# Splitting the per-batch attention (k^T v) matmuls over two PSUM banks by row tile, with a reordered a_diag layout and a moved wait

A Trainium2 kernel in raw Bass, reviewed for correctness before it was run.

## The reference

~~~python
import numpy as np
import jax
import jax.numpy as jnp
def _softmax(x, axis=-1):
    return jax.nn.softmax(x, axis=axis)
def _gelu(x):
    return jax.nn.gelu(x, approximate=True)
def _silu(x):
    return jax.nn.silu(x)
def _sigmoid(x):
    return jax.nn.sigmoid(x)
def _layernorm(x, axis=-1, eps=1e-05):
    m = jnp.mean(x, axis=axis, keepdims=True)
    v = jnp.var(x, axis=axis, keepdims=True)
    return (x - m) / jnp.sqrt(v + eps)
def _scatter_add(tgt, idx, src, axis=0):
    return tgt.at[idx].add(src)
def _segment_sum(src, seg, n):
    return jax.ops.segment_sum(src, seg, n)
kernel_name = 'mk_cond_seq_d1_seqx_r4_234aa5'
def setup_inputs(seed: int=0):
    np.random.seed(seed)
    _w = jnp.asarray
    def _rec_inputs():
        import jax
        import jax.numpy as jnp
        _rk = jax.random.key(seed)
        x = -0.0003929 + 0.9999 * jax.random.normal(jax.random.fold_in(_rk, 1), (32, 64, 256), jnp.float32)
        _lenS = 64 - jax.random.randint(jax.random.fold_in(_rk, 7), (32,), 0, max(1, 64 // 4) + 1, jnp.int32)
        _lenS2 = 64 - jax.random.randint(jax.random.fold_in(_rk, 8), (32,), 0, max(1, 64 // 4) + 1, jnp.int32)
        cond_2048 = 0.00782532 + 1.00527 * jax.random.normal(jax.random.fold_in(_rk, 11), (32, 512), jnp.float32)
        _validS = jnp.arange(64)[None, :] < _lenS[:, None]
        _validS2 = jnp.arange(64)[None, :] < _lenS2[:, None]
        _causal = jnp.tril(jnp.ones((64, 64), dtype=bool))
        mask_BxS_ik0 = jnp.where(jnp.broadcast_to(_validS[:, :], (32, 64)), 0, 1).astype(jnp.int32)
        return (x, cond_2048, mask_BxS_ik0)
    x, cond_2048, mask_BxS_ik0 = _rec_inputs()
    def _L0_cond_setup():
        import jax, jax.numpy as jnp
        import numpy as np
        H = 16
        LN_EPS = 1e-05
        def _layernorm(x, scale, bias):
            mu = jnp.mean(x, axis=-1, keepdims=True)
            var = jnp.var(x, axis=-1, keepdims=True)
            return (x - mu) * jax.lax.rsqrt(var + LN_EPS) * scale + bias
        key = jax.random.key(seed)
        ks = jax.random.split(key, 8)
        B, T, D, E = (4, 1024, 256, 512)
        s = 0.02
        return {'x': jax.random.normal(ks[0], (B, T, D), jnp.float32), 'emb': jax.random.normal(ks[1], (B, E), jnp.float32), 'src_mask': jax.random.randint(ks[2], (B, T), 0, 2).astype(jnp.int32), 'norm_scale': jnp.ones((D,), jnp.float32), 'norm_bias': jnp.zeros((D,), jnp.float32), 'Wq': jax.random.normal(ks[3], (D, D), jnp.float32) * s, 'bq': jnp.zeros((D,), jnp.float32), 'Wk': jax.random.normal(ks[4], (D, D), jnp.float32) * s, 'bk': jnp.zeros((D,), jnp.float32), 'Wv': jax.random.normal(ks[5], (D, D), jnp.float32) * s, 'bv': jnp.zeros((D,), jnp.float32), 'film_emb_W': jax.random.normal(ks[6], (E, 2 * D), jnp.float32) * s, 'film_emb_b': jnp.zeros((2 * D,), jnp.float32), 'film_norm_scale': jnp.ones((D,), jnp.float32), 'film_norm_bias': jnp.zeros((D,), jnp.float32), 'film_out_W': jax.random.normal(ks[7], (D, D), jnp.float32) * s, 'film_out_b': jnp.zeros((D,), jnp.float32)}
    _L0_cond_all = _L0_cond_setup()
    _L0_cond_in = {k: v for k, v in _L0_cond_all.items() if k in ('norm_scale', 'norm_bias', 'Wq', 'bq', 'Wk', 'bk', 'Wv', 'bv', 'film_emb_W', 'film_emb_b', 'film_norm_scale', 'film_norm_bias', 'film_out_W', 'film_out_b')}
    del _L0_cond_all
    return {'x': x, 'cond_2048': cond_2048, 'mask_BxS_ik0': mask_BxS_ik0, 'L0_cond_norm_scale': _L0_cond_in['norm_scale'], 'L0_cond_norm_bias': _L0_cond_in['norm_bias'], 'L0_cond_Wq': _L0_cond_in['Wq'], 'L0_cond_bq': _L0_cond_in['bq'], 'L0_cond_Wk': _L0_cond_in['Wk'], 'L0_cond_bk': _L0_cond_in['bk'], 'L0_cond_Wv': _L0_cond_in['Wv'], 'L0_cond_bv': _L0_cond_in['bv'], 'L0_cond_film_emb_W': _L0_cond_in['film_emb_W'], 'L0_cond_film_emb_b': _L0_cond_in['film_emb_b'], 'L0_cond_film_norm_scale': _L0_cond_in['film_norm_scale'], 'L0_cond_film_norm_bias': _L0_cond_in['film_norm_bias'], 'L0_cond_film_out_W': _L0_cond_in['film_out_W'], 'L0_cond_film_out_b': _L0_cond_in['film_out_b']}
def reference(x, cond_2048, mask_BxS_ik0, L0_cond_norm_scale, L0_cond_norm_bias, L0_cond_Wq, L0_cond_bq, L0_cond_Wk, L0_cond_bk, L0_cond_Wv, L0_cond_bv, L0_cond_film_emb_W, L0_cond_film_emb_b, L0_cond_film_norm_scale, L0_cond_film_norm_bias, L0_cond_film_out_W, L0_cond_film_out_b):
    import jax
    import jax.numpy as jnp
    def _L0_cond_ref(x, emb, src_mask, norm_scale, norm_bias, Wq, bq, Wk, bk, Wv, bv, film_emb_W, film_emb_b, film_norm_scale, film_norm_bias, film_out_W, film_out_b):
        import jax, jax.numpy as jnp
        import numpy as np
        H = 16
        LN_EPS = 1e-05
        def _layernorm(x, scale, bias):
            mu = jnp.mean(x, axis=-1, keepdims=True)
            var = jnp.var(x, axis=-1, keepdims=True)
            return (x - mu) * jax.lax.rsqrt(var + LN_EPS) * scale + bias
        B, T, D = x.shape
        dh = D // H
        xn = _layernorm(x, norm_scale, norm_bias)
        q = xn @ Wq + bq
        k = xn @ Wk + bk
        v = xn @ Wv + bv
        mask = (src_mask == 1)[:, :, None]
        k = jnp.where(mask, -jnp.inf, k)
        v = jnp.where(mask, 0.0, v)
        q = q.reshape(B, T, H, dh).transpose(0, 2, 1, 3)
        k = k.reshape(B, T, H, dh).transpose(0, 2, 1, 3)
        v = v.reshape(B, T, H, dh).transpose(0, 2, 1, 3)
        q = jax.nn.softmax(q, axis=-1)
        k = jax.nn.softmax(k, axis=2)
        attn = jnp.einsum('bhse,bhsd->bhed', k, v)
        y = jnp.einsum('bhtd,bhed->bhte', q, attn)
        y = y.transpose(0, 2, 1, 3).reshape(B, T, D)
        emb_out = jax.nn.silu(emb) @ film_emb_W + film_emb_b
        scale, shift = jnp.split(emb_out, 2, axis=-1)
        h = _layernorm(y, film_norm_scale, film_norm_bias) * (1.0 + scale[:, None, :]) + shift[:, None, :]
        h = jax.nn.silu(h) @ film_out_W + film_out_b
        return x + h
    x = _L0_cond_ref(x, cond_2048, mask_BxS_ik0, L0_cond_norm_scale, L0_cond_norm_bias, L0_cond_Wq, L0_cond_bq, L0_cond_Wk, L0_cond_bk, L0_cond_Wv, L0_cond_bv, L0_cond_film_emb_W, L0_cond_film_emb_b, L0_cond_film_norm_scale, L0_cond_film_norm_bias, L0_cond_film_out_W, L0_cond_film_out_b)
    return x
_drawn_inputs = setup_inputs
def setup_inputs(seed=0):
    import zlib
    import numpy as np
    out = dict(_drawn_inputs(seed))
    spreads = {'L0_cond_norm_scale': (1.0, 0.6),
     'L0_cond_norm_bias': (0.0, 0.1),
     'L0_cond_bq': (0.0, 0.336),
     'L0_cond_bk': (0.0, 0.8),
     'L0_cond_bv': (0.0, 0.1),
     'L0_cond_film_emb_b': (0.0, 0.279),
     'L0_cond_film_norm_scale': (1.0, 0.2),
     'L0_cond_film_norm_bias': (0.0, 0.43),
     'L0_cond_film_out_b': (0.0, 0.1)}
    factors = {}
    for name, (base, spread) in spreads.items():
        noise = np.random.default_rng([zlib.crc32(name.encode()), seed]).standard_normal(out[name].shape)
        drawn = base * np.exp(spread * noise) if base else spread * noise
        out[name] = jnp.asarray(drawn.astype(out[name].dtype))
    for name, factor in factors.items():
        out[name] = (out[name] * factor).astype(out[name].dtype)
    return out
~~~

## The kernel before

This version failed with a data race:

~~~text
PsumBankConflict: PSUM bank conflict (core 0): PE WRITE(ps6) and the earlier PE WRITE(ps6) both use PSUM bank 6, partitions 0-31, and nothing orders them: the earlier instruction is PE instruction #95 and engine PE is only synchronized with PE instructions through #83. PSUM collision: two Tensor Engine matmuls from different row tiles (stationary operands at SBUF partitions 0 and 64, tiling mode 64x32) write the same PSUM bank quadrant (partitions 0-31 and 0-31) without ordering. The PE array runs different row tiles of one tiling mode concurrently; on trn2 this is NRT error 1004 (PSUM_COLLISION) at 4 or more fp32 columns per matmul and silently wrong sums at 1-2 columns. Order the two with a semaphore wait, or put them on different banks. (neuron-cc's scheduler fences such pairs, in a pass concourse does not run; Tile serializes the accesses to each PSUM bank.)
Prior Instruction I-1281 :  PE Matmult out=[dt.float32@ps6_set+32:[[512, 32], [1, 32]]] in=[dt.float32@qk_t0_set+384:[[1024, 64], [1, 32]], dt.float32@v0_set+128:[[512, 64], [1, 32]]] start_tensor_calc=True stop_tensor_calc=True tile_size=(64, 32) tile_position=(0, 0) 
Current Instruction I-1285 :  PE Matmult out=[dt.float32@ps6_set+64:[[512, 32], [1, 32]]] in=[dt.float32@qk_t0_set+65792:[[1024, 64], [1, 32]], dt.float32@v0_set+32768:[[512, 64], [1, 32]]] start_tensor_calc=True stop_tensor_calc=True tile_size=(64, 32) tile_position=(64, 0) 
~~~

~~~python
from contextlib import ExitStack
import concourse.bass as bass
from concourse import mybir
F32 = mybir.dt.float32
F32R = mybir.dt.float32r
I32 = mybir.dt.int32
ALU = mybir.AluOpType
ACT = mybir.ActivationFunctionType
X = mybir.AxisListType.X
P = 128
EPS = 1e-5
MASKED = -1e30
MASKED_EXP = -3e38
class Unit:
    def __init__(self, pair, side):
        self.pair, self.side = pair, side
    def back(self, n):
        return Unit(self.pair + (self.side - n) // 2, (self.side - n) % 2)
    def times(self, n, plus=0):
        return self.pair * (2 * n) + (self.side * n + plus)
    def within(self, units):
        return not isinstance(self.pair, int) or 0 <= self.times(1) < units
def wait(engine, semaphore, value):
    if not isinstance(value, int) or value > 0:
        engine.wait_ge(semaphore, value)
def build(nc, x, cond, mask, norm_scale, norm_bias, wq, bq, wk, bk, wv, bv, film_w, film_b,
          film_scale, film_bias, out_w, out_b, consts, out):
    B, T, D = x.shape
    E = cond.shape[1]
    HEAD = 16
    H = D // HEAD
    KD = D // P
    KE = E // P
    TILES = 2
    UT = TILES * P
    UNITS = B * T // UT
    UB = UT // T
    TB = P // T
    PAIR = 2 * HEAD
    G = P // PAIR
    V0, K0, O0 = D, 2 * D, 3 * D
    ROWS = PAIR + 1
    STEPS = UNITS + 3
    LOOP = (4, UNITS - 2)
    assert KD == 2 and UB == 4 and P % T == 0 and H * HEAD == D
    x_u = x.rearrange("b t d -> (b t) d").rearrange("(u j p) d -> p u j d", j=TILES, p=P)
    out_u = out.rearrange("b t d -> (b t) d").rearrange("(u j p) d -> p u j d", j=TILES, p=P)
    with ExitStack() as ctx:
        def sb(name, shape, dt=F32):
            return ctx.enter_context(nc.sbuf_tensor(name, shape, dt))
        def sem(name):
            return ctx.enter_context(nc.semaphore(name))
        def bank(name):
            return ctx.enter_context(nc.psum_tensor(name, [P, 512], F32))
        const = sb("const", [P, P + PAIR + P // HEAD])
        ident = const[:, 0:P]
        head_mask = const[:, P:P + PAIR]
        head_ones = const[:, P + PAIR:P + PAIR + P // HEAD]
        w_raw = sb("w_raw", [P, KD, 4 * D])
        w_hi = sb("w_hi", [P, KD, 4 * D], F32R)
        w_lo = sb("w_lo", [P, KD, 4 * D], F32R)
        w_full = sb("w_full", [P, KD, 4 * D])
        VECS = 6 * KD
        vec_rows = sb("vec_rows", [VECS, P])
        cols = sb("cols", [P, VECS])
        n_scale, n_bias, f_scale, f_bias = (cols[:, i * KD:(i + 1) * KD] for i in range(4))
        emb_b = cols[:, 4 * KD:6 * KD]
        emb_b1 = sb("emb_b1", [P, 2 * KD])
        nb_wide = sb("nb_wide", [P, KD, ROWS])
        b_raw = sb("b_raw", [ROWS, 4 * D])
        b_full = sb("b_full", [ROWS, 4 * D])
        b_rows = sb("b_rows", [ROWS, 4 * D], F32R)
        one_rows = sb("one_rows", [ROWS, P], F32R)
        kt_rows = sb("kt_rows", [65, D], F32R)
        tok_rows = sb("tok_rows", [65, B * T], F32R)
        mask_raw = sb("mask_raw", [65, B * T], I32)
        film_raw = sb("film_raw", [P, KE, 2 * D])
        cond_s = sb("cond_s", [B, E])
        cond_t = sb("cond_t", [B, E])
        cond_silu = sb("cond_silu", [B, E])
        condT = sb("condT", [P, KE, B])
        film_1 = sb("film_1", [P, KD, B])
        film_2 = sb("film_2", [P, KD, B])
        film_g = sb("film_g", [P, KD, B])
        film_s = sb("film_s", [P, KD, B])
        power = sb("power", [P, TILES])
        def two(name, shape, dt=F32):
            return [sb(f"{name}{i}", shape, dt) for i in range(2)]
        xa = two("xa", [P, TILES, D])
        xr = two("xr", [P, TILES, D])
        bn = two("bn", [P, TILES, 6])
        mv = two("mv", [P, TILES, 2])
        var_e = two("var_e", [P, TILES])
        neg_mu = two("neg_mu", [P, TILES])
        rstd = two("rstd", [P, TILES])
        shift = two("shift", [P, TILES])
        z = two("z", [P, TILES, D])
        z_hi = two("z_hi", [P, KD, UT], F32R)
        z_lo = two("z_lo", [P, KD, UT], F32R)
        k_max = two("k_max", [P, KD * UB])
        k_sum = two("k_sum", [P, KD * UB])
        k_rec = two("k_rec", [P, KD * UB])
        k_exp = two("k_exp", [P, KD, UT])
        k_soft = two("k_soft", [P, KD, UT])
        q_max = two("q_max", [P, TILES, H])
        q_sub = two("q_sub", [P, TILES, D])
        q_exp = two("q_exp", [P, TILES, D])
        v = two("v", [P, TILES, D])
        qk_t = two("qk_t", [P, TILES, 2, KD, P])
        a_diag = two("a_diag", [P, UB, KD, P])
        q_rec = two("q_rec", [P, TILES, H])
        y = two("y", [P, TILES, D])
        bn2 = two("bn2", [P, TILES, 6])
        mv2 = two("mv2", [P, TILES, 2])
        var_e2 = two("var_e2", [P, TILES])
        neg_mu2 = two("neg_mu2", [P, TILES])
        rstd2 = two("rstd2", [P, TILES])
        shift2 = two("shift2", [P, TILES])
        yn = two("yn", [P, TILES, D])
        hp = two("hp", [P, KD, UT])
        th = two("th", [P, KD, UT])
        h2 = two("h2", [P, KD, UT])
        h_hi = two("h_hi", [P, KD, UT], F32R)
        h_lo = two("h_lo", [P, KD, UT], F32R)
        res = two("res", [P, TILES, D])
        ps_z, ps_k, ps_qv0, ps_qv1, ps_t0, ps_t1, ps_a, ps_y = [bank(f"ps{i}") for i in range(8)]
        ps_qv = [ps_qv0, ps_qv1]
        ps_t = [ps_t0, ps_t1]
        ps_h = ps_t
        ps_o = ps_y
        A_COLS = UB * KD * PAIR
        a_ps = ps_a[:, 0:A_COLS].rearrange("p (b k c) -> p b k c", b=UB, k=KD)
        den_ps = ps_a[:, A_COLS:A_COLS + TILES * H].rearrange("p (j h) -> p j h", j=TILES)
        s_vec, s_vecps = sem("s_vec"), sem("s_vecps")
        s_const, s_cols, s_wk, s_w, s_brow, s_wo, s_mask, s_cond, s_film = map(
            sem, ["s_const", "s_cols", "s_wk", "s_w", "s_brow", "s_wo", "s_mask", "s_cond", "s_film"])
        s_zeros, s_power, s_full, s_split, s_nbw, s_brps, s_bfull, s_brdy, s_krows, s_maskrow = map(
            sem, ["s_zeros", "s_power", "s_full", "s_split", "s_nbw", "s_brps", "s_bfull", "s_brdy",
                  "s_krows", "s_maskrow"])
        s_ctanh, s_csilu, s_ctps, s_ct, s_fps, s_f1, s_filmdone = map(
            sem, ["s_ctanh", "s_csilu", "s_ctps", "s_ct", "s_fps", "s_f1", "s_filmdone"])
        x_in = [sem("x_in0"), sem("x_in1")]
        r_in = [sem("r_in0"), sem("r_in1")]
        stored = [sem("stored0"), sem("stored1")]
        bn_done, aggr_done, stats_x, rstd_x, shift_x, z_done = map(
            sem, ["bn_done", "aggr_done", "stats_x", "rstd_x", "shift_x", "z_done"])
        zt_full, zhi_done, zlo_done = map(sem, ["zt_full", "zhi_done", "zlo_done"])
        kt_full, kmax_done, kexp_done, krec_done, ksoft_done = map(
            sem, ["kt_full", "kmax_done", "kexp_done", "krec_done", "ksoft_done"])
        qv_full, qmax_done, qsub_done, qexp_done, v_done = map(
            sem, ["qv_full", "qmax_done", "qsub_done", "qexp_done", "v_done"])
        t_full, t_read = map(sem, ["t_full", "t_read"])
        a_full, a_read = map(sem, ["a_full", "a_read"])
        y_full, qrec_done, y_read = map(sem, ["y_full", "qrec_done", "y_read"])
        bn2_done, aggr2_done, stats_y, rstd_y, shift_y, yn_done = map(
            sem, ["bn2_done", "aggr2_done", "stats_y", "rstd_y", "shift_y", "yn_done"])
        h_full, film_act, film_dve, tanh_done, silu_done, hhi_done, hlo_done = map(
            sem, ["h_full", "film_act", "film_dve", "tanh_done", "silu_done", "hhi_done", "hlo_done"])
        o_full, res_done = map(sem, ["o_full", "res_done"])
        block = ctx.enter_context(nc.Block())
        def steps(engine, step):
            for s in range(LOOP[0]):
                step(Unit(s // 2, s % 2))
            with engine.Fori(LOOP[0] // 2, LOOP[1] // 2) as pair:
                step(Unit(pair, 0))
                step(Unit(pair, 1))
            for s in range(LOOP[1], STEPS):
                step(Unit(s // 2, s % 2))
        @block.sync
        def _(sp):
            def load_x(u):
                if u.within(UNITS):
                    wait(sp, z_done, u.times(TILES, -TILES))
                    sp.dma_start(xa[u.side][:], x_u[:, u.times(1)]).then_inc(x_in[u.side], 16)
            load_x(Unit(0, 0))
            for i, (vec, n) in enumerate(((norm_scale, KD), (norm_bias, KD), (film_scale, KD), (film_bias, KD),
                                          (film_b, 2 * KD))):
                sp.dma_start(vec_rows[i * KD:i * KD + n, :], vec.rearrange("(k p) -> k p", p=P)).then_inc(s_vec, 16)
            sp.dma_start(w_raw[:, :, K0:K0 + D], wk.rearrange("(k p) n -> p k n", p=P)).then_inc(s_wk, 16)
            sp.dma_start(mask_raw[64:65, :], mask.rearrange("(a b) t -> a (b t)", a=1)).then_inc(s_mask, 16)
            sp.dma_start(w_raw[:, :, 0:D], wq.rearrange("(k p) n -> p k n", p=P)).then_inc(s_w, 16)
            sp.dma_start(w_raw[:, :, V0:V0 + D], wv.rearrange("(k p) n -> p k n", p=P)).then_inc(s_w, 16)
            load_x(Unit(0, 1))
            for i, w in enumerate((bq, bv, bk, out_b)):
                sp.dma_start(b_raw[:, i * D:(i + 1) * D],
                             w.rearrange("(a n) -> a n", a=1).to_broadcast([ROWS, D])
                             ).then_inc(s_brow, 16)
            sp.dma_start(cond_s[:], cond).then_inc(s_cond, 16)
            sp.dma_start(film_raw[:], film_w.rearrange("(k p) n -> p k n", p=P)).then_inc(s_film, 16)
            sp.dma_start(w_raw[:, :, O0:O0 + D], out_w.rearrange("(k p) n -> p k n", p=P)).then_inc(s_wo, 16)
            def step(s):
                load_x(s.back(-2))
                u = s.back(2)
                if u.within(UNITS):
                    wait(sp, res_done, u.times(1, -1))
                    sp.dma_start(xr[u.side][:], x_u[:, u.times(1)]).then_inc(r_in[u.side], 16)
                u = s.back(3)
                if u.within(UNITS):
                    wait(sp, res_done, u.times(1, 1))
                    sp.dma_start(out_u[:, u.times(1)], res[u.side][:]).then_inc(stored[u.side], 16)
            steps(sp, step)
            for side in range(2):
                sp.wait_ge(stored[side], 16 * UNITS // 2)
        @block.gpsimd
        def _(pool):
            nc.gpsimd.memset(power[:], -0.5).then_inc(s_power, 1)
            nc.gpsimd.memset(tok_rows[:].bitcast(F32), 0.0).then_inc(s_zeros, 1)
            nc.gpsimd.memset(kt_rows[:].bitcast(F32), 0.0).then_inc(s_zeros, 1)
            nc.gpsimd.memset(one_rows[:].bitcast(F32), 0.0).then_inc(s_zeros, 1)
            pool.wait_ge(s_zeros, 3)
            for row in (0, 32):
                nc.gpsimd.memset(tok_rows[row:row + 1, :].bitcast(F32), 1.0).then_inc(s_zeros, 1)
                nc.gpsimd.memset(one_rows[row:row + 1, :].bitcast(F32), 1.0).then_inc(s_zeros, 1)
            nc.gpsimd.memset(kt_rows[64:65, :].bitcast(F32), 1.0).then_inc(s_zeros, 1)
            def normalise(u, stats, var, negative, scale, scale_done, offset, offset_done, used, src, dst, done):
                wait(pool, stats, u.times(1, 1))
                nc.gpsimd.tensor_tensor(scale[u.side][:], var[u.side][:], power[:], ALU.pow).then_inc(scale_done, 1)
                wait(pool, scale_done, u.times(1, 1))
                nc.gpsimd.tensor_tensor(offset[u.side][:], negative[u.side][:], scale[u.side][:],
                                        ALU.mult).then_inc(offset_done, 1)
                wait(pool, offset_done, u.times(1, 1))
                wait(pool, used, u.times(1, -1))
                for j in range(TILES):
                    nc.gpsimd.tensor_scalar(dst[u.side][:, j], src[u.side][:, j], scale[u.side][:, j:j + 1],
                                            offset[u.side][:, j:j + 1], ALU.mult, ALU.add).then_inc(done, 1)
            def z_of(u):
                normalise(u, stats_x, var_e, neg_mu, rstd, rstd_x, shift, shift_x, zt_full, xa, z, z_done)
            pool.wait_ge(s_power, 1)
            pool.wait_ge(s_zeros, 8)
            z_of(Unit(0, 0))
            z_of(Unit(0, 1))
            def step(s):
                u = s
                if u.within(UNITS):
                    wait(pool, krec_done, u.times(1, 1))
                    wait(pool, t_full, u.times(TILES, -TILES))
                    nc.gpsimd.tensor_tensor(
                        k_soft[u.side][:].rearrange("p k (b t) -> p (k b) t", t=T),
                        k_exp[u.side][:].rearrange("p k (b t) -> p (k b) t", t=T),
                        k_rec[u.side][:, :, None].to_broadcast([P, KD * UB, T]), ALU.mult).then_inc(ksoft_done, 1)
                u = s.back(2)
                if u.within(UNITS):
                    wait(pool, hhi_done, u.times(1, 1))
                    wait(pool, o_full, u.times(1, -1))
                    nc.gpsimd.tensor_tensor(h_lo[u.side][:], h2[u.side][:], h_hi[u.side][:].bitcast(F32),
                                            ALU.subtract).then_inc(hlo_done, 1)
                u = s.back(-2)
                if u.within(UNITS):
                    z_of(u)
                u = s.back(1)
                if u.within(UNITS):
                    normalise(u, stats_y, var_e2, neg_mu2, rstd2, rstd_y, shift2, shift_y, h_full, y, yn, yn_done)
            steps(pool, step)
        @block.scalar
        def _(act):
            act.dma_start(const[:], consts).then_inc(s_const, 16)
            def z_high(u):
                wait(act, zt_full, u.times(1, 1))
                wait(act, qv_full, u.times(TILES, -TILES))
                nc.scalar.activation(z_hi[u.side][:], ps_z[:].rearrange("p (k t) -> p k t", k=KD),
                                     ACT.Copy).then_inc(zhi_done, 1)
            z_high(Unit(0, 0))
            act.wait_ge(s_cond, 16)
            nc.scalar.activation(cond_t[:], cond_s[:], ACT.Tanh, scale=0.5).then_inc(s_ctanh, 1)
            def step(s):
                u = s.back(1)
                if u.within(UNITS):
                    wait(act, y_full, u.times(1, -1))
                    for j in range(TILES):
                        wait(act, t_full, u.times(TILES, j + 1))
                        nc.scalar.activation(qk_t[u.side][:, j].rearrange("p a k t -> p (a k t)"), ps_t[j][:],
                                             ACT.Copy).then_inc(t_read, 1)
                u = s
                if u.within(UNITS):
                    wait(act, kmax_done, u.times(1, 1))
                    wait(act, ksoft_done, u.times(1, -1))
                    for k in range(KD):
                        for b in range(UB):
                            n = k * UB + b
                            last = nc.scalar.activation(
                                k_exp[u.side][:, k, b * T:(b + 1) * T], ps_k[:, n * T:(n + 1) * T], ACT.Exp,
                                bias=k_max[u.side][:, n:n + 1], accum_out=k_sum[u.side][:, n:n + 1])
                    last.then_inc(kexp_done, 1)
                def v_of(u, j):
                    wait(act, qsub_done, u.times(TILES, j + 1))
                    wait(act, a_full, u.times(1, -1))
                    nc.scalar.activation(v[u.side][:, j], ps_qv[j][:, V0:V0 + D], ACT.Copy).then_inc(v_done, 1)
                if u.within(UNITS):
                    v_of(u, 0)
                u = s.back(2)
                if u.within(UNITS):
                    wait(act, h_full, u.times(1, 1))
                    wait(act, silu_done, u.times(1, -1))
                    for b in range(UB):
                        at = u.times(UB, b)
                        last = nc.scalar.activation(
                            hp[u.side][:, 0, b * T:(b + 1) * T], ps_h[0][:, b * T:(b + 1) * T], ACT.Identity,
                            bias=film_s[:, 0, bass.ds(at, 1)], scale=film_g[:, 0, bass.ds(at, 1)])
                    last.then_inc(film_act, 1)
                    wait(act, film_act, u.times(1, 1))
                    wait(act, film_dve, u.times(1, 1))
                    nc.scalar.activation(th[u.side][:], hp[u.side][:], ACT.Tanh, scale=0.5).then_inc(tanh_done, 1)
                    wait(act, silu_done, u.times(1, 1))
                    wait(act, o_full, u.times(1, -1))
                    nc.scalar.activation(h_hi[u.side][:], h2[u.side][:], ACT.Copy).then_inc(hhi_done, 1)
                u = s
                if u.within(UNITS):
                    v_of(u, 1)
                    wait(act, qsub_done, u.times(TILES, TILES))
                    wait(act, t_full, u.times(TILES, -TILES))
                    nc.scalar.activation(q_exp[u.side][:], q_sub[u.side][:], ACT.Exp).then_inc(qexp_done, 1)
                u = s.back(-1)
                if u.within(UNITS):
                    z_high(u)
            steps(act, step)
        @block.vector
        def _(dve):
            def stats(u, src, ready, ready_at, used, bn_t, bn_sem, mv_t, aggr_sem, var, negative, done):
                wait(dve, ready, ready_at)
                wait(dve, used, u.times(1, -1))
                for j in range(TILES):
                    last = nc.vector.bn_stats(bn_t[u.side][:, j], src[u.side][:, j])
                last.then_inc(bn_sem, 1)
                wait(dve, bn_sem, u.times(1, 1))
                for j in range(TILES):
                    last = nc.vector.bn_aggr(mv_t[u.side][:, j], bn_t[u.side][:, j])
                last.then_inc(aggr_sem, 1)
                wait(dve, aggr_sem, u.times(1, 1))
                nc.vector.tensor_scalar(var[u.side][:], mv_t[u.side][:, :, 1], EPS, None, ALU.add)
                nc.vector.tensor_scalar(negative[u.side][:], mv_t[u.side][:, :, 0], -1.0, None,
                                        ALU.mult).then_inc(done, 1)
            def x_stats(u):
                stats(u, xa, x_in[u.side], (u.pair + 1) * 16, shift_x, bn, bn_done, mv, aggr_done, var_e,
                      neg_mu, stats_x)
            def z_low(u):
                wait(dve, zhi_done, u.times(1, 1))
                nc.vector.tensor_tensor(z_lo[u.side][:], ps_z[:].rearrange("p (k t) -> p k t", k=KD),
                                        z_hi[u.side][:].bitcast(F32), ALU.subtract).then_inc(zlo_done, 1)
            def split(c, at):
                dve.wait_ge(s_full, at)
                nc.vector.tensor_copy(w_hi[:, :, c:c + D], w_full[:, :, c:c + D]).then_inc(s_full, 1)
                dve.wait_ge(s_full, at + 1)
                nc.vector.tensor_tensor(w_lo[:, :, c:c + D], w_full[:, :, c:c + D],
                                        w_hi[:, :, c:c + D].bitcast(F32), ALU.subtract).then_inc(s_split, 1)
            def scaled(c):
                for k in range(KD):
                    last = nc.vector.tensor_scalar(w_full[:, k, c:c + D], w_raw[:, k, c:c + D],
                                                   n_scale[:, k:k + 1], None, ALU.mult)
                last.then_inc(s_full, 1)
            x_stats(Unit(0, 0))
            dve.wait_ge(s_vecps, 1)
            nc.vector.tensor_copy(cols[:], ps_t0[:, 0:VECS]).then_inc(s_cols, 1)
            dve.wait_ge(s_cols, 1)
            dve.wait_ge(s_wk, 16)
            scaled(K0)
            split(K0, 1)
            x_stats(Unit(0, 1))
            for k in range(KD):
                last = nc.vector.tensor_copy(nb_wide[:, k], n_bias[:, k:k + 1].to_broadcast([P, ROWS]))
            last.then_inc(s_nbw, 1)
            dve.wait_ge(s_mask, 16)
            dve.wait_ge(s_zeros, 8)
            nc.vector.tensor_scalar(tok_rows[64:65, :], mask_raw[64:65, :], 1.0, MASKED, ALU.is_equal,
                                    ALU.mult).then_inc(s_maskrow, 1)
            dve.wait_ge(s_brow, 64)
            dve.wait_ge(s_brps, 1)
            nc.vector.tensor_tensor(b_full[:, 0:2 * D], b_raw[:, 0:2 * D], ps_a[0:ROWS, :], ALU.add)
            nc.vector.tensor_tensor(b_full[:, K0:K0 + D], b_raw[:, K0:K0 + D], ps_y[0:ROWS, 0:D], ALU.add)
            nc.vector.tensor_copy(b_full[:, O0:O0 + D], b_raw[:, O0:O0 + D]).then_inc(s_bfull, 1)
            dve.wait_ge(s_bfull, 1)
            nc.vector.tensor_copy(b_rows[:], b_full[:]).then_inc(s_bfull, 1)
            dve.wait_ge(s_bfull, 2)
            nc.vector.tensor_tensor(b_rows[32:33, :], b_full[32:33, :], b_rows[32:33, :].bitcast(F32),
                                    ALU.subtract).then_inc(s_brdy, 1)
            dve.wait_ge(s_brdy, 1)
            nc.vector.tensor_copy(kt_rows[0:1, :], b_rows[0:1, K0:K0 + D].bitcast(F32))
            nc.vector.tensor_copy(kt_rows[32:33, :], b_rows[32:33, K0:K0 + D].bitcast(F32)).then_inc(s_krows, 1)
            dve.wait_ge(s_w, 32)
            scaled(0)
            split(0, 3)
            scaled(V0)
            split(V0, 5)
            z_low(Unit(0, 0))
            dve.wait_ge(s_ctanh, 1)
            nc.vector.scalar_tensor_tensor(cond_silu[:], cond_t[:], 1.0, cond_s[:], ALU.add,
                                           ALU.mult).then_inc(s_csilu, 1)
            dve.wait_ge(s_wo, 16)
            nc.vector.tensor_scalar(w_full[:, :, O0:O0 + D], w_raw[:, :, O0:O0 + D], 0.5, None,
                                    ALU.mult).then_inc(s_full, 1)
            split(O0, 7)
            nc.vector.tensor_scalar(emb_b1[:], emb_b, 1.0, None, ALU.add).then_inc(s_f1, 1)
            dve.wait_ge(s_ctps, 1)
            nc.vector.tensor_copy(condT[:], ps_t1[:, 0:KE * B].rearrange("p (k b) -> p k b", k=KE)).then_inc(s_ct, 1)
            for side in range(2):
                last = nc.vector.memset(a_diag[side][:], 0.0)
            last.then_inc(s_f1, 1)
            dve.wait_ge(s_f1, 2)
            dve.wait_ge(s_fps, 1)
            for k in range(KD):
                nc.vector.tensor_scalar(film_1[:, k], ps_t0[:, k * B:(k + 1) * B], 0.5, emb_b1[:, k:k + 1],
                                        ALU.mult, ALU.add)
                last = nc.vector.tensor_scalar(film_2[:, k], ps_t0[:, (KD + k) * B:(KD + k + 1) * B], 0.5,
                                               emb_b[:, KD + k:KD + k + 1], ALU.mult, ALU.add)
            last.then_inc(s_f1, 1)
            dve.wait_ge(s_f1, 3)
            for k in range(KD):
                nc.vector.tensor_scalar(film_g[:, k], film_1[:, k], f_scale[:, k:k + 1], None, ALU.mult)
                last = nc.vector.scalar_tensor_tensor(film_s[:, k], film_1[:, k], f_bias[:, k:k + 1],
                                                      film_2[:, k], ALU.mult, ALU.add)
            last.then_inc(s_filmdone, 1)
            def q_of(u, j):
                wait(dve, qv_full, u.times(TILES, j + 1))
                wait(dve, qexp_done, u.times(1, -1))
                q = ps_qv[j][:, 0:D].rearrange("p (h c) -> p h c", c=HEAD)
                nc.vector.tensor_reduce(q_max[u.side][:, j], q, X, ALU.max).then_inc(qmax_done, 1)
                wait(dve, qmax_done, u.times(TILES, j + 1))
                nc.vector.tensor_tensor(q_sub[u.side][:, j].rearrange("p (h c) -> p h c", c=HEAD), q,
                                        q_max[u.side][:, j, :, None].to_broadcast([P, H, HEAD]),
                                        ALU.subtract).then_inc(qsub_done, 1)
            def step(s):
                u = s
                if u.within(UNITS):
                    wait(dve, kt_full, u.times(1, 1))
                    wait(dve, kexp_done, u.times(1, -1))
                    nc.vector.tensor_reduce(k_max[u.side][:], ps_k[:].rearrange("p (n t) -> p n t", t=T), X,
                                            ALU.max, negate=True).then_inc(kmax_done, 1)
                u = s.back(3)
                if u.within(UNITS):
                    wait(dve, o_full, u.times(1, 1))
                    wait(dve, r_in[u.side], (u.pair + 1) * 16)
                    wait(dve, stored[u.side], u.pair * 16)
                    nc.vector.tensor_tensor(res[u.side][:].rearrange("p j d -> p (j d)"), ps_o[:],
                                            xr[u.side][:].rearrange("p j d -> p (j d)"), ALU.add).then_inc(res_done, 1)
                u = s
                if u.within(UNITS):
                    q_of(u, 0)
                u = s.back(1)
                if u.within(UNITS):
                    wait(dve, a_full, u.times(1, 1))
                    wait(dve, y_full, u.times(1, -1))
                    for g in range(G):
                        r = slice(g * PAIR, (g + 1) * PAIR)
                        last = nc.vector.tensor_tensor(
                            a_diag[u.side][r, :, :, r].rearrange("p b k c -> p (b k) c"),
                            ps_a[r, 0:A_COLS].rearrange("p (n c) -> p n c", c=PAIR),
                            head_mask[r, None, :].to_broadcast([PAIR, UB * KD, PAIR]), ALU.mult)
                    last.then_inc(a_read, 1)
                u = s
                if u.within(UNITS):
                    wait(dve, kexp_done, u.times(1, 1))
                    wait(dve, ksoft_done, u.times(1, -1))
                    nc.vector.reciprocal(k_rec[u.side][:], k_sum[u.side][:]).then_inc(krec_done, 1)
                u = s.back(2)
                if u.within(UNITS):
                    wait(dve, h_full, u.times(1, 1))
                    for b in range(UB):
                        at = u.times(UB, b)
                        last = nc.vector.tensor_scalar(
                            hp[u.side][:, 1, b * T:(b + 1) * T], ps_h[1][:, b * T:(b + 1) * T],
                            film_g[:, 1, bass.ds(at, 1)], film_s[:, 1, bass.ds(at, 1)], ALU.mult, ALU.add)
                    last.then_inc(film_dve, 1)
                    wait(dve, tanh_done, u.times(1, 1))
                    wait(dve, hlo_done, u.times(1, -1))
                    nc.vector.scalar_tensor_tensor(h2[u.side][:].rearrange("p k t -> p (k t)"),
                                                   th[u.side][:].rearrange("p k t -> p (k t)"), 1.0,
                                                   hp[u.side][:].rearrange("p k t -> p (k t)"),
                                                   ALU.add, ALU.mult).then_inc(silu_done, 1)
                u = s
                if u.within(UNITS):
                    q_of(u, 1)
                u = s.back(-1)
                if u.within(UNITS):
                    z_low(u)
                u = s.back(-2)
                if u.within(UNITS):
                    x_stats(u)
                u = s.back(1)
                if u.within(UNITS):
                    wait(dve, y_full, u.times(1, 1))
                    nc.vector.reciprocal(q_rec[u.side][:], den_ps).then_inc(qrec_done, 1)
                    wait(dve, qrec_done, u.times(1, 1))
                    wait(dve, yn_done, u.times(TILES, -TILES))
                    nc.vector.tensor_tensor(
                        y[u.side][:].rearrange("p j (h c) -> p (j h) c", c=HEAD),
                        ps_y[:].rearrange("p (n c) -> p n c", c=HEAD),
                        q_rec[u.side][:].rearrange("p j h -> p (j h)")[:, :, None].to_broadcast([P, TILES * H, HEAD]),
                        ALU.mult).then_inc(y_read, 1)
                    stats(u, y, y_read, u.times(1, 1), shift_y, bn2, bn2_done, mv2, aggr2_done, var_e2,
                          neg_mu2, stats_y)
            steps(dve, step)
        @block.tensor
        def _(pe):
            def z_transposed(u):
                wait(pe, z_done, u.times(TILES, TILES))
                wait(pe, zlo_done, u.times(1, 0))
                for k in range(KD):
                    for j in range(TILES):
                        last = nc.tensor.transpose(ps_z[:, k * UT + j * P:k * UT + (j + 1) * P],
                                                   z[u.side][:, j, k * P:(k + 1) * P], ident)
                last.then_inc(zt_full, 1)
            def parts(hi, lo, other_hi, other_lo):
                return ((hi, other_hi), (hi, other_lo), (lo, other_hi))
            pe.wait_ge(s_const, 16)
            pe.wait_ge(s_vec, 16 * 5)
            nc.tensor.transpose(ps_t0[:, 0:VECS], vec_rows[:], ident[0:VECS, 0:VECS]).then_inc(s_vecps, 1)
            z_transposed(Unit(0, 0))
            pe.wait_ge(s_nbw, 1)
            pe.wait_ge(s_w, 32)
            for k in range(KD):
                nc.tensor.matmul(ps_a[0:ROWS, :], nb_wide[:, k], w_raw[:, k, 0:2 * D], start=k == 0, stop=k == KD - 1)
            for k in range(KD):
                last = nc.tensor.matmul(ps_y[0:ROWS, 0:D], nb_wide[:, k], w_raw[:, k, K0:K0 + D],
                                        start=k == 0, stop=k == KD - 1)
            last.then_inc(s_brps, 1)
            pe.wait_ge(s_csilu, 1)
            for k in range(KE):
                last = nc.tensor.transpose(ps_t1[:, k * B:(k + 1) * B], cond_silu[:, k * P:(k + 1) * P],
                                           ident[0:B, 0:B])
            last.then_inc(s_ctps, 1)
            pe.wait_ge(s_ct, 1)
            pe.wait_ge(s_film, 16)
            for c in range(2 * KD):
                for k in range(KE):
                    last = nc.tensor.matmul(ps_t0[:, c * B:(c + 1) * B], film_raw[:, k, c * P:(c + 1) * P],
                                            condT[:, k], start=k == 0, stop=k == KE - 1)
            last.then_inc(s_fps, 1)
            pe.wait_ge(s_split, 4)
            pe.wait_ge(s_krows, 1)
            pe.wait_ge(s_maskrow, 1)
            pe.wait_ge(s_zeros, 8)
            pe.wait_ge(s_filmdone, 1)
            def qv(u, j):
                wait(pe, qsub_done, u.times(TILES, j + 1 - TILES))
                wait(pe, v_done, u.times(TILES, j + 1 - TILES))
                t = slice(j * P, (j + 1) * P)
                nc.tensor.matmul(ps_qv[j][:], one_rows[:], b_rows[:, 0:2 * D], start=True, stop=False)
                for k in range(KD):
                    for n, (a, w) in enumerate(parts(z_hi, z_lo, w_hi, w_lo)):
                        last = nc.tensor.matmul(ps_qv[j][:], a[u.side][:, k, t], w[:, k, 0:2 * D],
                                                start=False, stop=k == KD - 1 and n == 2)
                last.then_inc(qv_full, 1)
            def step(s):
                u = s
                if u.within(UNITS):
                    wait(pe, zhi_done, u.times(1, 1))
                    wait(pe, zlo_done, u.times(1, 1))
                    wait(pe, kexp_done, u.times(1, 0))
                    for c in range(KD):
                        dst = ps_k[:, c * UT:(c + 1) * UT]
                        ch = slice(K0 + c * P, K0 + (c + 1) * P)
                        for k in range(KD):
                            for n, (a, w) in enumerate(parts(z_hi, z_lo, w_hi, w_lo)):
                                nc.tensor.matmul(dst, w[:, k, ch], a[u.side][:, k], start=k == 0 and n == 0,
                                                 stop=False)
                        last = nc.tensor.matmul(dst, kt_rows[:, c * P:(c + 1) * P],
                                                tok_rows[:, bass.ds(u.times(UT), UT)], start=False, stop=True)
                    last.then_inc(kt_full, 1)
                u = s.back(3)
                if u.within(UNITS):
                    wait(pe, hlo_done, u.times(1, 1))
                    wait(pe, y_read, u.times(1, 2))
                    for j in range(TILES):
                        dst = ps_o[:, j * D:(j + 1) * D]
                        t = slice(j * P, (j + 1) * P)
                        for k in range(KD):
                            for n, (a, w) in enumerate(parts(h_hi, h_lo, w_hi, w_lo)):
                                nc.tensor.matmul(dst, a[u.side][:, k, t], w[:, k, O0:O0 + D],
                                                 start=k == 0 and n == 0, stop=False)
                        last = nc.tensor.matmul(dst, one_rows[:], b_rows[:, O0:O0 + D], start=False, stop=True)
                    last.then_inc(o_full, 1)
                u = s.back(1)
                if u.within(UNITS):
                    wait(pe, qexp_done, u.times(1, 1))
                    wait(pe, ksoft_done, u.times(1, 1))
                    wait(pe, film_act, u.times(1, -1))
                    wait(pe, film_dve, u.times(1, -1))
                    for j in range(TILES):
                        wait(pe, t_read, u.times(TILES, j + 1 - TILES))
                        for k in range(KD):
                            nc.tensor.transpose(ps_t[j][:, k * P:(k + 1) * P],
                                                q_exp[u.side][:, j, k * P:(k + 1) * P], ident)
                        for k in range(KD):
                            last = nc.tensor.transpose(ps_t[j][:, D + k * P:D + (k + 1) * P],
                                                       k_soft[u.side][:, k, j * P:(j + 1) * P], ident)
                        last.then_inc(t_full, 1)
                if s.within(UNITS):
                    qv(s, 0)
                if u.within(UNITS):
                    wait(pe, t_read, u.times(TILES, TILES))
                    wait(pe, v_done, u.times(TILES, TILES))
                    wait(pe, a_read, u.times(1, 0))
                    wait(pe, qrec_done, u.times(1, 0))
                    for b in range(UB):
                        j, r = b // TB, slice(b % TB * T, (b % TB + 1) * T)
                        for k in range(KD):
                            for g in range(G):
                                c = slice(k * P + g * PAIR, k * P + (g + 1) * PAIR)
                                last = nc.tensor.matmul(
                                    a_ps[g * PAIR:(g + 1) * PAIR, b, k], v[u.side][r, j, c],
                                    qk_t[u.side][r, j, 1].rearrange("p k t -> p (k t)")[:, c],
                                    start=True, stop=True)
                    last.then_inc(a_full, 1)
                h = s.back(2)
                if h.within(UNITS):
                    wait(pe, yn_done, h.times(TILES, TILES))
                    if not u.within(UNITS):
                        wait(pe, t_read, UNITS * TILES)
                    for k in range(KD):
                        for j in range(TILES):
                            last = nc.tensor.transpose(ps_h[k][:, j * P:(j + 1) * P],
                                                       yn[h.side][:, j, k * P:(k + 1) * P], ident)
                    last.then_inc(h_full, 1)
                if s.within(UNITS):
                    qv(s, 1)
                n = s.back(-1)
                if n.within(UNITS):
                    z_transposed(n)
                if u.within(UNITS):
                    wait(pe, a_read, u.times(1, 1))
                    wait(pe, y_read, u.times(1, 0))
                    wait(pe, res_done, u.times(1, -1))
                    for j in range(TILES):
                        for k in range(KD):
                            nc.tensor.matmul(den_ps[:, j, k * H // KD:(k + 1) * H // KD], qk_t[u.side][:, j, 0, k],
                                             head_ones, start=True, stop=True)
                        for k in range(KD):
                            for i in range(TB):
                                r = slice(i * T, (i + 1) * T)
                                last = nc.tensor.matmul(ps_y[r, j * D + k * P:j * D + (k + 1) * P],
                                                        qk_t[u.side][:, j, 0, k, r], a_diag[u.side][:, j * TB + i, k],
                                                        start=True, stop=True)
                    last.then_inc(y_full, 1)
            steps(pe, step)
_INS = ["x", "cond_2048", "mask_BxS_ik0", "L0_cond_norm_scale", "L0_cond_norm_bias", "L0_cond_Wq", "L0_cond_bq",
        "L0_cond_Wk", "L0_cond_bk", "L0_cond_Wv", "L0_cond_bv", "L0_cond_film_emb_W", "L0_cond_film_emb_b",
        "L0_cond_film_norm_scale", "L0_cond_film_norm_bias", "L0_cond_film_out_W", "L0_cond_film_out_b"]
def kernel(**inputs):
    import numpy as np
    import concourse.bacc as bacc
    from concourse.bass_utils import run_bass_kernel_spmd
    nc = bacc.Bacc("TRN2", target_bir_lowering=False, num_devices=1)
    arrays, args = {}, []
    for name in _INS:
        a = np.ascontiguousarray(inputs[name])
        arrays[name] = a
        args.append(nc.dram_tensor(name, a.shape, mybir.dt.from_np(a.dtype), kind="ExternalInput").ap())
    p, head = np.arange(128), 16
    consts = np.concatenate([np.eye(128), p[:, None] % 32 // head == np.arange(32)[None] // head,
                             p[:, None] // head == np.arange(128 // head)[None]], axis=1).astype(np.float32)
    arrays["consts"] = consts
    args.append(nc.dram_tensor("consts", consts.shape, F32, kind="ExternalInput").ap())
    shape = inputs["x"].shape
    args.append(nc.dram_tensor("out", shape, F32, kind="ExternalOutput").ap())
    build(nc, *args)
    return run_bass_kernel_spmd(nc, [arrays], core_ids=[0]).results[0]["out"]
~~~

## The change

The 64-row k^T v matmuls run from stationary rows 0-63 and from rows 64-127, and the previous version let both row tiles write one PSUM bank. This version gives each row tile its own bank through `a_bank = [ps_a, ps_y]`: the first batch of a 128-token tile goes to `ps_a` and the second to `ps_y`, which is idle at that point of the step. `a_diag` becomes `[P, TB, TILES, KD, P]`, so that each bank is evacuated with one masked multiply per 32-partition group. The `res_done` wait moves ahead of these matmuls, because `ps_y` also holds the output projection of an older unit.

~~~diff
--- before.py
+++ after.py
@@ -106,9 +106,9 @@
         q_sub = two("q_sub", [P, TILES, D])
         q_exp = two("q_exp", [P, TILES, D])
         v = two("v", [P, TILES, D])
         qk_t = two("qk_t", [P, TILES, 2, KD, P])
-        a_diag = two("a_diag", [P, UB, KD, P])
+        a_diag = two("a_diag", [P, TB, TILES, KD, P])
         q_rec = two("q_rec", [P, TILES, H])
         y = two("y", [P, TILES, D])
         bn2 = two("bn2", [P, TILES, 6])
         mv2 = two("mv2", [P, TILES, 2])
@@ -127,11 +127,11 @@
         ps_qv = [ps_qv0, ps_qv1]
         ps_t = [ps_t0, ps_t1]
         ps_h = ps_t
         ps_o = ps_y
-        A_COLS = UB * KD * PAIR
-        a_ps = ps_a[:, 0:A_COLS].rearrange("p (b k c) -> p b k c", b=UB, k=KD)
-        den_ps = ps_a[:, A_COLS:A_COLS + TILES * H].rearrange("p (j h) -> p j h", j=TILES)
+        A_COLS = TILES * KD * PAIR
+        a_bank = [ps_a, ps_y]
+        den_ps = ps_a[:, 256:256 + TILES * H].rearrange("p (j h) -> p j h", j=TILES)
         s_vec, s_vecps = sem("s_vec"), sem("s_vecps")
         s_const, s_cols, s_wk, s_w, s_brow, s_wo, s_mask, s_cond, s_film = map(
             sem, ["s_const", "s_cols", "s_wk", "s_w", "s_brow", "s_wo", "s_mask", "s_cond", "s_film"])
         s_zeros, s_power, s_full, s_split, s_nbw, s_brps, s_bfull, s_brdy, s_krows, s_maskrow = map(
@@ -437,14 +437,15 @@
                 u = s.back(1)
                 if u.within(UNITS):
                     wait(dve, a_full, u.times(1, 1))
                     wait(dve, y_full, u.times(1, -1))
-                    for g in range(G):
-                        r = slice(g * PAIR, (g + 1) * PAIR)
-                        last = nc.vector.tensor_tensor(
-                            a_diag[u.side][r, :, :, r].rearrange("p b k c -> p (b k) c"),
-                            ps_a[r, 0:A_COLS].rearrange("p (n c) -> p n c", c=PAIR),
-                            head_mask[r, None, :].to_broadcast([PAIR, UB * KD, PAIR]), ALU.mult)
+                    for i in range(TB):
+                        for g in range(G):
+                            r = slice(g * PAIR, (g + 1) * PAIR)
+                            last = nc.vector.tensor_tensor(
+                                a_diag[u.side][r, i, :, :, r].rearrange("p j k c -> p (j k) c"),
+                                a_bank[i][r, 0:A_COLS].rearrange("p (n c) -> p n c", c=PAIR),
+                                head_mask[r, None, :].to_broadcast([PAIR, TILES * KD, PAIR]), ALU.mult)
                     last.then_inc(a_read, 1)
                 u = s
                 if u.within(UNITS):
                     wait(dve, kexp_done, u.times(1, 1))
@@ -589,17 +590,20 @@
                     wait(pe, t_read, u.times(TILES, TILES))
                     wait(pe, v_done, u.times(TILES, TILES))
                     wait(pe, a_read, u.times(1, 0))
                     wait(pe, qrec_done, u.times(1, 0))
-                    for b in range(UB):
-                        j, r = b // TB, slice(b % TB * T, (b % TB + 1) * T)
+                    wait(pe, res_done, u.times(1, -1))
+                    for j in range(TILES):
                         for k in range(KD):
-                            for g in range(G):
-                                c = slice(k * P + g * PAIR, k * P + (g + 1) * PAIR)
-                                last = nc.tensor.matmul(
-                                    a_ps[g * PAIR:(g + 1) * PAIR, b, k], v[u.side][r, j, c],
-                                    qk_t[u.side][r, j, 1].rearrange("p k t -> p (k t)")[:, c],
-                                    start=True, stop=True)
+                            for i in range(TB):
+                                for g in range(G):
+                                    r = slice(i * T, (i + 1) * T)
+                                    c = slice(k * P + g * PAIR, k * P + (g + 1) * PAIR)
+                                    at = (j * KD + k) * PAIR
+                                    last = nc.tensor.matmul(
+                                        a_bank[i][g * PAIR:(g + 1) * PAIR, at:at + PAIR], v[u.side][r, j, c],
+                                        qk_t[u.side][r, j, 1].rearrange("p k t -> p (k t)")[:, c],
+                                        start=True, stop=True)
                     last.then_inc(a_full, 1)
                 h = s.back(2)
                 if h.within(UNITS):
                     wait(pe, yn_done, h.times(TILES, TILES))
@@ -617,18 +621,17 @@
                     z_transposed(n)
                 if u.within(UNITS):
                     wait(pe, a_read, u.times(1, 1))
                     wait(pe, y_read, u.times(1, 0))
-                    wait(pe, res_done, u.times(1, -1))
                     for j in range(TILES):
                         for k in range(KD):
                             nc.tensor.matmul(den_ps[:, j, k * H // KD:(k + 1) * H // KD], qk_t[u.side][:, j, 0, k],
                                              head_ones, start=True, stop=True)
                         for k in range(KD):
                             for i in range(TB):
                                 r = slice(i * T, (i + 1) * T)
                                 last = nc.tensor.matmul(ps_y[r, j * D + k * P:j * D + (k + 1) * P],
-                                                        qk_t[u.side][:, j, 0, k, r], a_diag[u.side][:, j * TB + i, k],
+                                                        qk_t[u.side][:, j, 0, k, r], a_diag[u.side][:, i, j, k],
                                                         start=True, stop=True)
                     last.then_inc(y_full, 1)
             steps(pe, step)
 _INS = ["x", "cond_2048", "mask_BxS_ik0", "L0_cond_norm_scale", "L0_cond_norm_bias", "L0_cond_Wq", "L0_cond_bq",
~~~

## The check

The check is the build for the chip, then a run in the instruction-level simulator with its race detector on. The run must end, and the outputs must be finite and agree with the reference within bounds. The ways it can end:

A. it passes
B. a data race: two accesses to the same memory (SBUF, PSUM or DRAM) that nothing orders, a PSUM bank conflict among them
C. a semaphore race: a wait that different increments can meet, or an increment or clear that is not ordered with a wait and can change what the wait sees
D. deadlock or hang: instructions wait on each other for ever, whether the build finds the cycle, the simulator stops, or the run times out
E. NaN or inf turns up in an output or on the way
F. wrong values: finite, but they differ from the reference by more than the check allows
G. a read of memory that was never written or still holds another tile's data, or an access out of bounds
H. the build refuses the kernel: no space, an operand or instruction that the hardware rules do not allow, or a check of the builder such as low-precision accumulation
I. the chip stops the program with an error

## The review, before the run

Sizes: UNITS = 32·64/256 = 8, STEPS = 11, and the Fori covers steps 4 and 5. At step s the kernel handles attention for unit u = s-1, FiLM for s-2 and the output projection for s-3.

**Row tiles (the earlier fault).** Stationary rows 0-63 now write only `ps_a`, and rows 64-127 write only `ps_y`. Within a bank, the four `g` values use four different quadrants. This conflict is closed.

**Layout.** `at = (j * KD + k) * PAIR` fills columns 0-127. DVE reads them as (j k) c into `a_diag[r, i, :, :, r]`, whose j and k strides merge (256, 128). The y matmul reads `a_diag[:, i, j, k]`, which matches. The off-diagonal blocks stay zero from the setup memset. `den_ps` sits at columns 256-287, clear of A. Each matmul is its own start/stop group. Total `a_diag` size is unchanged.

**ps_a.** A(u) follows `a_read >= u` and `qrec_done >= u`, so the previous A and den reads have ended. den(u) follows `a_read >= u+1`. Safe.

**ps_y in setup.** DVE reads the bias product before `s_krows`, and PE waits for `s_krows` before its steps. Safe.

**ps_y in the steps.** The bank now has three writers: o(s-3), A(s-1) with i=1, and y(s-1). DVE reads it for `res`, `a_diag` and `y`.
- A against the `res` read: `wait(pe, res_done, u.times(1, -1))` asks for s-2, which is res(s-3). Safe.
- y(u) against the `a_diag` read: `wait(pe, a_read, u.times(1, 1))`. Safe.
- A(u) against the y(u-1) read needs `y_read >= u` before A. The line `wait(pe, y_read, u.times(1, 0))` still stands after A, in front of the den matmuls. A itself waits only on `t_read`, `v_done`, `a_read`, `qrec_done` and `res_done`.

From step 3 on, the gap is covered by accident. The o block runs earlier in the same step and waits `y_read, u.times(1, 2)` = s-1, exactly the value A needs.

At step 2 there is no o block, because `s.back(3)` is unit -1. For A(1), the waits before the first `ps_y` write are:
- kt(2): `zhi_done >= 3`, `zlo_done >= 3`, `kexp_done >= 2`;
- transposes: `qexp_done >= 2`, `ksoft_done >= 2`, old `t_read`;
- qv(2,0): `qsub_done >= 3`, `v_done >= 3`;
- A(1): `t_read >= 4`, `v_done >= 4`, `a_read >= 1`, `qrec_done >= 1`; the `res_done` value is 0 and is skipped.

The latest DVE instruction among these is the reciprocal that raises `qrec_done`. The next DVE compute instruction is the multiply reading `ps_y[:]` with `.then_inc(y_read, 1)`. ACT's step-2 `t_read` depends on no later DVE work, since its `y_full` wait is 0 and skipped. Nothing therefore orders DVE's read of all 512 columns of `ps_y` for unit 0 against PE's write of columns 0-127 for unit 1. The Trainium skill's PSUM page says two engines on one bank and quadrant must be separated by a semaphore. A detector that follows semaphores reports this pair whatever the timing.

**A later fault, present before the change.** The last step (s=10, u=7) waits `y_read >= 9`, while `y_read` rises once per unit, to 8. PE would hang there. The same place lacks a `res_done` wait between o(6) and o(7). Both lie far beyond step 2.

**Other counts.** `a_full` and `a_read` rise once per unit. The final increments come after all matmuls or multiplies of their group. Semaphore use is otherwise unchanged.

**Numerics.** The softmax, FiLM and hi/lo split are untouched, and the A product has the same terms.

Least trusted: the wait list in front of the A matmuls at step 2, where `qrec_done` stands in for the missing `y_read`.

Chances: A 1%, B 91%, C 1%, D 4%, E 0.5%, F 1%, G 0.5%, H 0.5%, I 0.5%.

Forecast: B.

## The result

The version failed with a data race.

~~~text
PsumBankConflict: PSUM bank conflict (core 0): PE WRITE(ps7) and the earlier DVE READ(ps7) both use PSUM bank 7, partitions 0-31, and nothing orders them: the earlier instruction is DVE instruction #88 and engine PE is only synchronized with DVE instructions through #87. Two engines may not access one 2048-byte PSUM bank within the same 32-partition quadrant at the same time, reads included and whether or not their bytes overlap (here partitions 0-127 on DVE and 0-31 on PE): the bank is one single-ported RAM per partition and the hardware does not arbitrate. On trn2 the NEFF runs to completion and NRT reports TRAINIUM_NC_ERROR_TYPE_PSUM_COLLISION (NRT_EXEC_COMPLETED_WITH_ERR, code 1004), a colliding read can return corrupted data and a colliding Activation or DVE write is mostly dropped; measured for every pairing of a PE write, an Activation read or write and a DVE read or write in one block, clean across quadrants and across banks. Order the two with a semaphore wait, or put them on different banks. (neuron-cc's scheduler fences such pairs, in a pass concourse does not run; Tile serializes the accesses to each PSUM bank.)
Prior Instruction I-764 : DVE TensorTensor wait:S[qrec_done]>=1 out=[dt.float32@y0_set:[[512, 128], [1, 512]]] in=[dt.float32@ps7_set:[[512, 128], [1, 512]], dt.float32@q_rec0_set:[[32, 128], [1, 32], [0, 16]]] op=AluOpType.mult  update:S[y_read]++1
Current Instruction I-1415 :  PE Matmult out=[dt.float32@ps7_set:[[512, 32], [1, 32]]] in=[dt.float32@qk_t1_set+65792:[[1024, 64], [1, 32]], dt.float32@v1_set+32768:[[512, 64], [1, 32]]] start_tensor_calc=True stop_tensor_calc=True tile_size=(64, 32) tile_position=(64, 0) 
~~~

## The repair

A later version passed the same check. Against the failing version:

~~~diff
--- before.py
+++ after.py
@@ -559,7 +559,8 @@
                 u = s.back(3)
                 if u.within(UNITS):
                     wait(pe, hlo_done, u.times(1, 1))
-                    wait(pe, y_read, u.times(1, 2))
+                    y_unit = u.back(-1) if u.back(-1).within(UNITS) else u
+                    wait(pe, y_read, y_unit.times(1, 1))
                     for j in range(TILES):
                         dst = ps_o[:, j * D:(j + 1) * D]
                         t = slice(j * P, (j + 1) * P)
@@ -591,6 +592,7 @@
                     wait(pe, v_done, u.times(TILES, TILES))
                     wait(pe, a_read, u.times(1, 0))
                     wait(pe, qrec_done, u.times(1, 0))
+                    wait(pe, y_read, u.times(1, 0))
                     wait(pe, res_done, u.times(1, -1))
                     for j in range(TILES):
                         for k in range(KD):
@@ -621,7 +623,6 @@
                     z_transposed(n)
                 if u.within(UNITS):
                     wait(pe, a_read, u.times(1, 1))
-                    wait(pe, y_read, u.times(1, 0))
                     for j in range(TILES):
                         for k in range(KD):
                             nc.tensor.matmul(den_ps[:, j, k * H // KD:(k + 1) * H // KD], qk_t[u.side][:, j, 0, k],
~~~

## Which parts matter

Each of these was run through the same check:

- only the part of the repair at lines 562 to 562 (from `wait(pe, y_read, u.times(1, 2))`) of the failing version: failed with a data race, as before
- only the part of the repair at lines 594 to 594 (from `wait(pe, res_done, u.times(1, -1))`) of the failing version: deadlocked ("DeadlockException: Deadlock detected! / simulate(): machine quiescent with 33 timeline(s) still parked — deadlock: /   core 0 I-1189: parked on SemWait { wait: SyncWait { sync_type: semaphore, id: 173, ant_name: Some("o_full"), wait_mode: sem_ge_imm, wait_value: Some(8), wait_reg: None }, receive_overhead_ns: 11 }")
- only the part of the repair at lines 624 to 624 (from `wait(pe, y_read, u.times(1, 0))`) of the failing version: failed with a data race, as before
- the repair without its part at lines 562 to 562 (from `wait(pe, y_read, u.times(1, 2))`) of the failing version: deadlocked ("DeadlockException: Deadlock detected! / simulate(): machine quiescent with 33 timeline(s) still parked — deadlock: /   core 0 I-1189: parked on SemWait { wait: SyncWait { sync_type: semaphore, id: 173, ant_name: Some("o_full"), wait_mode: sem_ge_imm, wait_value: Some(8), wait_reg: None }, receive_overhead_ns: 11 }")
- the repair without its part at lines 594 to 594 (from `wait(pe, res_done, u.times(1, -1))`) of the failing version: failed with a data race, as before
- the repair without its part at lines 624 to 624 (from `wait(pe, y_read, u.times(1, 0))`) of the failing version: passed the check

## Why

**The pair in the message.** The earlier instruction is the DVE TensorTensor with `wait:S[qrec_done]>=1`. It reads all 512 columns of ps7 into `y0_set` and raises `y_read`. That is the `y` multiply of unit 0, at the end of DVE's step 1.

The later instruction is a PE matmul with `v1_set+32768` and `qk_t1_set+65792`. The row of `v` is 512 elements, so 32768 is partition 64, j = 0, column 0. Side 1 with the unit-0 read as its predecessor is unit 1 in step 2. This is the first write to `a_bank[1]`, which is `ps_y`.

**Why nothing orders them.** Before the change, the k^T v product went to `ps_a` alone, and `wait(pe, y_read, u.times(1, 0))` in front of the den and y matmuls came early enough. The change lets the product write `ps_y` earlier in the step. It moved the `res_done` wait forward with it but left the `y_read` wait behind.

In step 2, PE reaches that matmul with `qrec_done >= 1` as its newest knowledge of DVE. The reciprocal raises that value, and the `y` multiply is the next DVE compute instruction. This agrees with the message: the read is #88 and PE is synchronized through #87.

**Why later steps are covered.** From step 3 the output-projection block runs first and waits `y_read, u.times(1, 2)`. For unit s-3 that is s-1, the value the product needs. In step 2, `s.back(3)` is unit -1, so the block is skipped.

**The repair line that removes the race.** The new `wait(pe, y_read, u.times(1, 0))` in front of the product asks in step 2 for `y_read >= 1`, which the reading multiply itself raises. It cures the race, because the write then follows the completed read. The repair without it failed with a data race.

**The line at 562.** It mends a separate fault that was already there. In step 10 the block handles unit 7, and `u.times(1, 2)` is 9. `y_read` rises once per unit, so it stops at 8.

On PE the wait for 9 stands before the unit-7 projection that raises `o_full` to 8. On DVE, `wait(dve, o_full, u.times(1, 1))` for unit 7 asks for that 8 before the `res` add. PE can never pass, so DVE waits on PE for ever. The new code uses the unit itself when no next unit exists, so it waits for 8.

Both runs with the line at 594 and without the one at 562 deadlocked with `o_full` at wait value 8. Among the `o_full` waits only DVE's reaches 8. The printed text does not show PE's own parked wait; that part comes from the count.

**The line at 624.** Deleting the old wait has no bearing on the result. The repair without that deletion passed, since the new wait, earlier on PE, already asks for the same value.

**Not settled.** The runs do not show whether the two accesses overlapped in simulated time. The tool reports the missing order, not a collision at a given moment.

## On a chip

The race can do harm if the two overlap in time: the Trainium skill's PSUM page records that a PE write and a VectorE read of one bank and quadrant at once raise PSUM_COLLISION (status 1004) and that the read mostly returns wrong data. Here the matmuls also overwrite columns 0-127 that the multiply may still have to read, so `y` of unit 0 could be wrong. Whether the timing on a chip would bring them together is not shown. Whatever that timing, PE's wait for `y_read` 9 in step 10 cannot be met, so this version would also hang there.

## The review in hindsight

The forecast was right, and so was the pair. The deciding step was listing the readers and writers of `ps_y` and then taking step 2 by itself: "At step 2 there is no o block, because `s.back(3)` is unit -1." Without that, the wait inside the o block would have seemed to cover every trip. Placing the gap between the reciprocal and the multiply matches the tool's #87 and #88.

The later hang was also right: the runs that removed the race without the line at 562 deadlocked.

One remark was wrong in effect: "The same place lacks a `res_done` wait between o(6) and o(7)." No such wait is written, but the order exists. In DVE's step 9 the `res` add of unit 6 precedes the `silu_done` increment of unit 7. ACT's `h_hi` waits for that, Pool's `h_lo` waits for `hhi_done`, and PE waits `hlo_done >= 8` before o(7). The passing version adds no `res_done` wait there.

## What to carry to other kernels

When a PSUM bank gains a new writer earlier in a step, list every wait that guarded its old first write and check for each whether the new write needs it in front too. Here `res_done` and `y_read` had to come first, but `wait(pe, a_read, u.times(1, 1))` had to stay behind, since that value is raised after DVE has read the new write's result, and moving it would deadlock. Check the first and last trips separately, because a wait inside a block that is skipped there orders nothing. A semaphore raised by the instruction just before a read does not cover that read. For each wait on the last trip, compare its value with the total number of increments, since a first fault can hide an unreachable wait behind it.
